# A change to a kernel

A Trainium2 kernel in raw Bass. Each change is traced through the code before it is run; then its result is given, and at the end why.

## The inputs

From the reference program:

~~~python
kernel_name = 'mk_vit_tower_d2_tok_img1024_r4_3e6fa6'
~~~

The reference program's inputs, by name, type and shape:

~~~text
x: float32 [16, 3, 112, 112]
L0_tok_W: float32 [256, 768]
L0_attn_Wq: float32 [256, 256]
L0_attn_Wk: float32 [256, 256]
L0_attn_Wv: float32 [256, 256]
L0_attn_Wb: float32 [256, 4]
L0_attn_conv_q: float32 [4, 256]
L0_attn_conv_k: float32 [4, 256]
L0_attn_conv_v: float32 [4, 256]
L0_attn_g_rms: float32 [64]
L0_attn_Wo: float32 [256, 256]
L0_attn_ln_g: float32 [256]
L0_attn_ln_b: float32 [256]
L0_ffn_wr: float32 [256, 8]
L0_ffn_br: float32 [8]
L0_ffn_w1: float32 [8, 256, 1024]
L0_ffn_b1: float32 [8, 1024]
L0_ffn_w2: float32 [8, 1024, 256]
L0_ffn_b2: float32 [8, 256]
L1_attn_norm_in_w: float32 [256]
L1_attn_conv_w: float32 [256, 1, 4]
L1_attn_conv_b: float32 [256]
L1_attn_q_w: float32 [256, 1024]
L1_attn_k_w: float32 [256, 1024]
L1_attn_v_w: float32 [256, 1024]
L1_attn_out_w: float32 [1024, 256]
L1_attn_alpha_w: float32 [256, 1024]
L1_attn_alpha_b: float32 [1024]
L1_attn_beta_w: float32 [256, 16]
L1_attn_beta_b: float32 [16]
L1_attn_head_norm_w: float32 [16, 64]
L1_attn_u1_w: float32 [256, 64]
L1_attn_u1_b: float32 [64]
L1_attn_u2_w: float32 [64, 256]
L1_attn_u2_b: float32 [256]
L1_attn_ff_norm_w: float32 [256]
L1_attn_ff_w1: float32 [256, 1024]
L1_attn_ff_w3: float32 [256, 1024]
L1_attn_ff_w2: float32 [1024, 256]
L1_ffn_w1: float32 [1024, 256]
L1_ffn_b1: float32 [1024]
L1_ffn_w2: float32 [256, 1024]
L1_ffn_b2: float32 [256]
~~~

## The kernel

This version passes the check below. Parts that the changes do not touch are left out, as marked.

~~~python
import concourse.bass as bass
from concourse import mybir
from contextlib import ExitStack
F32 = mybir.dt.float32
BF16 = mybir.dt.bfloat16
I32 = mybir.dt.int32
E4M3 = mybir.dt.float8e4
E5M10 = mybir.dt.float16
ALU = mybir.AluOpType
ACT = mybir.ActivationFunctionType
AX = mybir.AxisListType
P = 128
B, T, TP = 16, 49, 64
D, KT = 256, 2
BP, HB = B // 2, B // 2
HN = HB * T
PATCH, PK = 768, 6
E, FF, FT = 8, 1024, 8
# ... lines 19 to 24 stand in the diff
PAR, _at = {}, 0
for _name, _n in (("convq", 8), ("convk", 8), ("convv", 8), ("g_rms", 1), ("ln_g", 2), ("ln_b", 2),
                  ("norm_in", 2), ("conv_w", 8), ("conv_b", 2), ("alpha_b", 8), ("head_norm", 8),
# ... lines 28 to 31 left out
CON, _at = {}, 0
for _name, _n in (("mean", P), ("pick", 62), ("ident", P), ("tie", E), ("eps5", 1), ("eps6", 1),
                  ("ones", P), ("upto_rows", P), ("valid", 1), ("first", 1), ("second", 1), ("pad_rows", B // 2), ("sizes", 7), ("tiles", 14)):
    CON[_name] = (_at, _n)
# ... lines 36 to 42 stand in the diff
def tower(nc, patches, tok_w, qkv0_w, wo0, small_w, moe_w1, moe_w2, moe_b1, moe_b2, rows, params, consts, masks,
          qka_w, v_w, out_w, u2_w, ff_w13, ff_w2, ffn_w1, ffn_w2, out):
    ctx = ExitStack()
    with ctx:
        def sb(name, cols, dt=F32):
            return ctx.enter_context(nc.sbuf_tensor(name, [P, cols], dt))
        def sem(name):
            return ctx.enter_context(nc.semaphore(name))
# ... lines 51 to 53 left out
        small = sb("small", 2 * (4 + 8 + 16 + 64))
# ... lines 55 to 58 left out
        Y = sb("Y", KT * B * TP)[:, :].rearrange("p (k b t) -> p k b t", k=KT, b=B)
        work = sb("work", 4 * B * TP)
        WK = work[:, :].rearrange("p (s b t) -> p s b t", s=4, b=B)
        XC, SQ = WK[:, 0:2], WK[:, 2:4]
        sd = sb("sd", 2 * HN)[:, :].rearrange("p (n b t) -> p n b t", n=2, b=HB)
        ss = sb("ss", B * TP)[:, :].rearrange("p (b t) -> p b t", b=B)
        sys_cols = sb("sys_cols", 2 * 2 * 2 * BL)[:, :].rearrange("p (k c t) -> p k c t", k=2, c=2)
        root = sb("root", 2 * P)
# ... lines 67 to 77 left out
        def at(off, n):
            assert off + n <= AR, (off, n)
            return arena[:, off:off + n]
        PS = ctx.enter_context(nc.psum_tensor("PS", [P, 8, 512], F32))
        def bank(i, p=slice(0, P)):
            return PS[p, i, 0:HN].rearrange("p (b t) -> p b t", b=HB)
        def c(name):
            return con[:, CON[name][0]:CON[name][0] + CON[name][1]]
        def mask(name):
            return msk[:, MASK[name][0]:MASK[name][0] + MASK[name][1]]
        def pcol(name, j=0, p=slice(0, P)):
            return par[p, PAR[name][0] + j:PAR[name][0] + j + 1]
        def half(x, n, t0=0):
            if len(x.shape) == 3:
                return x[:, HB * n:HB * n + HB, t0:t0 + T]
            return x[:, :, HB * n:HB * n + HB, t0:t0 + T]
        def over(x, k):
            return x.unsqueeze(1).broadcast_to([x.shape[0], k] + list(x.shape[1:]))
# ... lines 96 to 123 left out
        MW1 = [w[:, 0:2048].rearrange("p (k n) -> p k n", k=KT) for w in MW]
        MW2 = [w[:, 2048:4096].rearrange("p (f n) -> p f n", f=FT) for w in MW]
# ... lines 126 to 133 stand in the diff
        NS1, TS1, TX1 = at(S0, BL * 4 * BL), at(S0 + 2500, BL * 4 * BL), at(S0 + 5000, BL * P)
        U1 = at(S0 + 8200, H1 * BP * T).rearrange("p (h b t) -> p h b t", h=H1, b=BP)
# ... lines 136 to 147 stand in the diff
        FW13 = at(S0, KT * 2 * 1024).rearrange("p (k c n) -> p k c n", k=KT, c=2)
        FW2 = at(S0 + 4096, FT * D).rearrange("p (f n) -> p f n", f=FT)
# ... lines 150 to 163 left out
        zeroed = sem("zeroed")
        fill_ready = sem("fill_ready")
        def spin(n, i):
            for _ in range(n):
                nc.tensor.matmul(PS[:, i, 0:2 * P], fill[:, 0:P], fill, start=True, stop=True)
# ... lines 169 to 229 left out
        class Delta:
# ... lines 231 to 259 left out
            def pool(self, pool):
# ... lines 261 to 265 left out
                for g in range(self.NGO):
# ... lines 267 to 271 left out
                    for k in range(2):
                        nc.gpsimd.tensor_tensor(
                            self.TX[:, t, :, k * BL:(k + 1) * BL], self.TS[:, t, :, k * BL:(k + 1) * BL],
                            sys_cols[0:self.S, 1, :, k * BL + t.start:k * BL + t.stop].rearrange("p c t -> p t c")
                            .unsqueeze(3).broadcast_to([self.S, n, 2, BL]), ALU.mult).then_inc(self.s["scaled"], 1)
                for h in range(self.nh):
                    self.wait(pool, "z_kept", h + 1)
                    w = self.W[:, :, h * DH:(h + 1) * DH]
                    nc.gpsimd.tensor_tensor(w, w, self.ZT[h % 2], ALU.subtract).then_inc(self.s["w_kept"], 1)
            @property
# ... lines 282 to 291 stand in the diff
                        self.wait(pe, "lengths", self.n_lengths)
                        nc.tensor.transpose(PS[0:self.S, 5, 0:P], beta_k[:, 0:self.S], c("ident"))
                        nc.tensor.transpose(PS[0:self.S, 5, P:2 * P], inv_k[:, 0:self.S], c("ident")) \
# ... lines 295 to 301 left out
            def dve_solve(self, dve):
                S = self.S
# ... lines 304 to 352 left out
            def pe_out(self, pe):
                S = self.S
# ... lines 355 to 364 left out
            def act_roots(self, act):
                S = self.S
# ... lines 367 to 374 stand in the diff
                self.wait(act, "turned_in", self.NGI)
                nc.scalar.activation(self.Am, self.Am, ACT.Copy, scale=c("first")).then_inc(self.s["a_masked"], 1)
# ... lines 377 to 387 left out
            def part(self, cc, n=T):
                return slice(TP * cc, TP * cc + n)
            def kept(self, eng, what, h):
# ... lines 391 to 446 left out
                def project(f):
                    self.wait(pe, "y_kept", 2 * (f + 1))
                    for u in range(4):
                        m = nc.tensor.matmul(bank(4 + u), self.OW[:, f, (u // 2) * P:(u // 2 + 1) * P],
                                             half(self.OT[:, f], u % 2), start=(f == 0), stop=(f == n - 1))
                    m.then_inc(self.s["proj_mm"], 1)
# ... lines 453 to 546 left out
        qk_sq, qk_sum, qk_done = [sem("qk0_" + x) for x in ("squared", "summed", "kept")]
# ... lines 548 to 557 left out
        gathered = [sem(f"answers_gathered{i}") for i in range(BP // 2)]
        stored = [sem(f"answers_stored{i}") for i in range(2)]
        xs_loaded = [sem(f"rows_loaded{i}") for i in range(3)]
        xt_mm, xt_kept, up_mm, gelu, down_mm, y_kept, y_turned, moe_res = [
            sem("moe_" + x) for x in ("rows_turned", "rows_kept", "up", "gelu", "down", "kept",
                                      "turned", "res")]
        ln_d = Norm(H, X, "eps5")
# ... lines 565 to 573 stand in the diff
        ow_kept = sem("ow_kept")
        rms_ff = Norm(X, None, "eps6", center=False)
        rff = sem("rms_ff_out")
        ff_mm, ff_silu, ff_g, ff_down, ff_res = [sem("ff_" + x) for x in ("mm", "silu", "gated", "down", "res")]
        ln_e = Norm(H, X, "eps5")
        wq_kept, bq_step, l_mm, l_quant, l_down, l_kept, fin = [
# ... lines 580 to 608 stand in the diff
            return nc.vector.tensor_copy(sc[:, 4], PS[:, 5, 0:BP * E].rearrange("p (b e) -> p b e", b=BP))
# ... lines 610 to 653 left out
        def _(sp):
# ... lines 655 to 683 left out
            for j in range(NT):
                sp.wait_ge(y_kept, j + 1)
                sp.dma_start(answers[j * P:(j + 1) * P, :], YS[:, j % 2]).then_inc(stored[j % 2], 16)
                if j + 3 < NT:
                    sp.wait_ge(xt_mm, j + 1)
                    load_rows(j + 3)
                if j + NW < NT:
# ... lines 691 to 697 stand in the diff
            sp.dma_start(FW13, ff_w13).then_inc(loads["ff13"], 16)
            sp.dma_start(FW2, ff_w2).then_inc(loads["ff2"], 16)
            sp.dma_start(LW1, ffn_w1).then_inc(loads["ffn1"], 16)
            sp.dma_start(LW2, ffn_w2).then_inc(loads["ffn2"], 16)
# ... lines 702 to 708 left out
        def _(pool):
            nc.gpsimd.memset(ZR, 0.0).then_inc(zeroed, 1)
            for x in (CV, KQ, VF):
                nc.gpsimd.memset(x, 0.0).then_inc(zeroed, 1)
            for x in (X, Y, ss, A0, PT0):
# ... lines 714 to 720 stand in the diff
            for b in range(BP):
# ... lines 722 to 726 left out
            for b in range(BP):
                pool.indirect_dma_start(YG[:, b], None, answers,
# ... lines 729 to 780 stand in the diff
            act.wait_ge(loads["consts"], 96)
            for u in range(4):
                act.wait_ge(tok_mm, u + 1)
                nc.scalar.activation(half(H[:, u // 2], u % 2), bank(u), ACT.Copy).then_inc(tok_kept, 1)
            ln_a.act(act)
            act.wait_ge(zeroed, 2)
# ... lines 787 to 810 left out
            for j in range(NT):
# ... lines 812 to 814 left out
                for f in range(FT):
                    if f % 4 == 0:
                        act.wait_ge(up_mm, 2 * j + f // 4 + 1)
                    nc.scalar.activation(G[:, j % 2, f], PS[:, 4 + 2 * (j % 2) + f // 4, (f % 4) * P:(f % 4 + 1) * P],
                                         ACT.Gelu, bias=MB1[j % NW][:, f:f + 1]).then_inc(gelu, 1)
            ln_d.act(act)
            rms_in.act(act, wait_on(Norm.s["done"], ln_d.vc + 2))
            for k in range(KT):
                act.wait_ge(conv1, 4 * (k + 1))
# ... lines 824 to 848 stand in the diff
                nc.scalar.activation(sd[0:DH, n], bank(5 + n, slice(0, DH)), ACT.Silu,
                                     bias=pcol("u1_b", 0, slice(0, DH))).then_inc(gate_act, 1)
            for u in range(4):
                act.wait_ge(gate_mm, 3 + u)
                nc.scalar.activation(half(Y[:, u // 2], u % 2), bank(7), ACT.Sigmoid,
                                     bias=pcol("u2_b", u // 2)).then_inc(gate_act, 1)
# ... lines 855 to 865 left out
            for f in range(FT):
# ... lines 867 to 869 left out
                nc.scalar.activation(HQ[:, f % 4].rearrange("p (n x) -> p n x", n=2),
                                     PS[:, 4 + 2 * (f % 2):6 + 2 * (f % 2), 0:HN], ACT.Relu,
                                     bias=pcol("ffn_b1", f), saturate=False).then_inc(l_quant, 1)
            act.wait_ge(bq_step, 2)
            for v in range(4):
                k, n = v // 2, v % 2
                act.wait_ge(l_down, FT + v)
                nc.scalar.activation(YQ[:, k, HB * n:HB * n + HB], bank(v), ACT.Identity,
                                     bias=pcol("ffn_b2", k)).then_inc(l_kept, 1)
        @block.tensor
        def _(pe):
# ... lines 881 to 902 left out
            pe.wait_ge(zeroed, 9)
            for b in range(BP):
                for k in range(KT):
                    m = nc.tensor.matmul(PS[:, 0, b * H0:(b + 1) * H0],
                                         X[:, k, 2 * b:2 * b + 2].rearrange("p b t -> p (b t)"), wb0[:, k],
# ... lines 908 to 919 stand in the diff
                if b >= 4:
                    pe.wait_ge(v0_kept, b - 3)
                for k in range(KT):
# ... lines 923 to 929 stand in the diff
                if u >= 2:
                    pe.wait_ge(pairs0_kept, 2 * (u - 1))
                for hd in range(2):
# ... lines 933 to 973 left out
                    m = nc.tensor.transpose(PS[:, j % 2, k * P:(k + 1) * P], XS[:, j % 3, k * P:(k + 1) * P], c("ident"))
# ... lines 975 to 1011 left out
                    m = nc.tensor.transpose(PS[:, 4 + b % 4, k * P:(k + 1) * P], YG[:, b, k * P:(k + 1) * P], c("ident"))
# ... lines 1013 to 1017 left out
            for b in range(BP):
                for k in range(KT):
                    m = nc.tensor.matmul(PS[:, 0, b * H1:(b + 1) * H1],
# ... lines 1021 to 1087 stand in the diff
                if u >= 4:
                    pe.wait_ge(v1_kept, u - 3)
                for k in range(KT):
                    m = nc.tensor.matmul(PS[:, 4 + u % 4, :], Y[:, k, 2 * b:2 * b + 2].rearrange("p b t -> p (b t)"),
# ... lines 1092 to 1109 stand in the diff
                for k in range(KT):
                    m = nc.tensor.matmul(bank(5 + n, slice(0, DH)), u1[:, k], half(X[:, k], n),
# ... lines 1112 to 1173 left out
        def _(dve):
# ... lines 1175 to 1177 left out
            dve.wait_ge(zeroed, 9)
            ln_a.dve(dve)
            taps = ("convq", "convk", "convv")
            dst0 = [KQ[:, 0, 1], KQ[:, 1, 1], KQ[:, 0, 0], KQ[:, 1, 0], VF[:, 0], VF[:, 1]]
# ... lines 1182 to 1190 stand in the diff
                nc.vector.tensor_tensor(W0[:, b].rearrange("p (h v) -> p h v", h=H0),
                                        PS[:, b % 4, 0:D].rearrange("p (h v) -> p h v", h=H0),
                                        bt.broadcast_to([P, H0, DH]), ALU.mult).then_inc(v0_kept, 1)
            for u in range(4):
                g, q_ = u // 2, u % 2
                dve.wait_ge(pairs0_mm, u + 1)
                src = PS[:, 2 * (u % 2):2 * (u % 2) + 2, 0:8 * T].rearrange("p h (b c t) -> p h b c t", b=4, c=2)
# ... lines 1198 to 1240 left out
            for n in range(2):
                rms_in.dve_invert(dve, n)
                for k in range(KT):
                    nc.vector.scalar_tensor_tensor(XP1[:, k, HB * n:HB * n + HB, 3:52], half(X[:, k], n),
                                                   pcol("norm_in", k), sd[:, n], ALU.mult, ALU.mult).then_inc(cvw, 1)
            dve.wait_ge(cvw, 5)
            for k in range(KT):
                conv(dve, Y[:, k, :, 0:T], XP1[:, k], "conv_w", TAPS * k, pcol("conv_b", k), conv1, 4 * k)
            dve.wait_ge(b1_mm, 1)
            nc.vector.tensor_tensor(beta_tok[:, :].rearrange("p (h b) -> p h b", h=H1),
# ... lines 1251 to 1257 stand in the diff
                bt = beta_tok[:, :].rearrange("p (h b) -> p h b", h=H1)[:, 8 * n:8 * n + 8, b:b + 1]
# ... lines 1259 to 1322 stand in the diff
            for u in range(4):
                k, n = u // 2, u % 2
                nc.vector.tensor_tensor(half(Y[:, k], n), half(Y[:, k], n), bank(4 + u), ALU.mult).then_inc(ow_kept, 1)
# ... lines 1326 to 1333 left out
            for f in range(FT):
                for n in range(2):
                    dve.wait_ge(ff_silu, 2 * f + n + 1)
                    g_ = G1[:, f % 3, n * HN:(n + 1) * HN]
# ... lines 1338 to 1364 left out
def _constants(np):
# ... lines 1366 to 1385 left out
    def mput(name, f, toks):
        for i in range(T):
            for s, t in enumerate(toks):
                m[i, MASK[name][0] + s] = m[TP + i, MASK[name][0] + s] = f(i, t)
# ... lines 1390 to 1398 stand in the diff
    import concourse.bacc as bacc
# ... lines 1400 to 1414 left out
    small = np.concatenate([_tiles(np, a[k], KT).reshape(P, -1) for k in
# ... lines 1416 to 1446 left out
~~~

## The check

Each version is built for the chip and then run in the instruction-level simulator with its race detector on. The run must end, and the outputs must be finite and agree with the reference within bounds. A version can fail by a data race, a semaphore race, a deadlock, NaN or inf, wrong values, a read of memory that it has not written, or a refusal by the build. The simulator fills memory that was never written with NaN and refuses most reads of bytes that still belong to an earlier tile. The race detector takes semaphore waits and drains, with what follows from them, as order. Queue order serves between TensorE's matmuls and transposes, except in the row-tile case below; on another engine it does not order a compute instruction's write after an earlier compute instruction's read, whatever the distance. It also counts as data races, when nothing orders them, two engines on one PSUM bank and 32-partition quadrant, reads included; two matmuls from different row tiles of one tiling mode into one bank and quadrant; and two Pool instructions in which different Q7 cores both read or both write the same 16 partitions, the cores being counted from each operand's start partition. A wait on an engine's compute instruction covers its earlier compute instructions. Most reads of SBUF or PSUM bytes last written under another tensor's name are refused, padding included.

## Change 1, to the kernel above

~~~diff
--- before.py
+++ after.py
@@ -19,6 +19,7 @@
 H0, H1, DH = 4, 16, 64
 TAPS = 4
 LEVELS = (1, 2, 4, 8, 16, 32)
+LAG = 3
 NT = 14
 BL = 25
 NSLOT = 24
@@ -36,7 +37,7 @@
     _at += _n
 NCON = _at
 MASK, _at = {}, 0
-for _name, _n in [("strict", T), ("upto", T), ("diag", T)] + [(f"level{h}", NSLOT) for h in LEVELS]:
+for _name, _n in [("strict", T), ("upto", T), ("diag", T)] + [(f"level{h}", NSLOT) for h in LEVELS[:4]]:
     MASK[_name] = (_at, _n)
     _at += _n
 NMASK = _at
@@ -126,8 +127,8 @@
         MB1 = [at(18592 + 8 * i, 8) for i in range(NW)]
         MB2 = [at(18592 + 8 * NW + D * i, D) for i in range(NW)]
         ZR = at(24608, NT * D)
-        A1 = at(0, H1 * BP * T).rearrange("p (h b t) -> p h b t", h=H1, b=BP)
-        PT1 = at(6272, H1 * BP * T).rearrange("p (h b t) -> p h b t", h=H1, b=BP)
+        AP1 = at(0, H1 * BP * 2 * T).rearrange("p (h b c t) -> p h b c t", h=H1, b=BP, c=2)
+        A1, PT1 = AP1[:, :, :, 0], AP1[:, :, :, 1]
         W1 = at(12544, BP * H1 * DH).rearrange("p (b n) -> p b n", b=BP)
         OT1 = at(0, FT * B * T).rearrange("p (k b t) -> p k b t", k=FT, b=B)
         S0 = 12544 + 8192
@@ -136,12 +137,10 @@
         D1 = at(S0, H1 * BP * DH).rearrange("p (h b v) -> p h b v", h=H1, b=BP)
         XP1 = at(S0, KT * B * 52).rearrange("p (k b t) -> p k b t", k=KT, b=B)
         big = B * TP
-        QB = [at(S0 + i * big, big).rearrange("p (b t) -> p b t", b=B) for i in range(2)]
-        KB = [at(S0 + (2 + i) * big, big).rearrange("p (b t) -> p b t", b=B) for i in range(2)]
-        PB = [at(S0 + (4 + i) * big, big).rearrange("p (b t) -> p b t", b=B) for i in range(2)]
-        SB = at(S0 + 6 * big, big).rearrange("p (b t) -> p b t", b=B)
-        KI = [at(S0 + (7 + i) * big, big).rearrange("p (b t) -> p b t", b=B) for i in range(2)]
-        MV = [at(S0 + 9 * big + i * 768, 768).rearrange("p (b c s) -> p b c s", b=B, c=2) for i in range(2)]
+        NSET, BT = 4, B * T
+        K_SET = [at(S0 + 4 * BT * i, BT).rearrange("p (b t) -> p b t", b=B) for i in range(NSET)]
+        KQ_SET = [at(S0 + 4 * BT * i + BT, 2 * BT).rearrange("p (c b t) -> p c b t", c=2, b=B) for i in range(NSET)]
+        DECAY_SET = [at(S0 + 4 * BT * i + 3 * BT, BT).rearrange("p (b t) -> p b t", b=B) for i in range(NSET)]
         VW = at(S0 + 10752, KT * 1024).rearrange("p (k n) -> p k n", k=KT)
         OW = at(S0 + 8200 + 6272, FT * D).rearrange("p (f n) -> p f n", f=FT)
         GW = [at(S0 + 12800 + i * KT * 3 * P, KT * 3 * P).rearrange("p (k c n) -> p k c n", k=KT, c=3) for i in range(2)]
@@ -282,10 +281,9 @@
             def n_lengths(self):
                 return 4 + (self.root_add is not None)
             def pe_in(self, pe):
-                for b in range(BP):
-                    m = nc.tensor.transpose(PS[:, 4, b * 32:(b + 1) * 32],
-                                            ss[0:32, 2 * b:2 * b + 2].rearrange("p b t -> p (b t)"),
-                                            c("ident")[0:32, 0:32])
+                for m_ in range(4):
+                    m = nc.tensor.transpose(PS[:, 4, m_ * P:(m_ + 1) * P],
+                                            ss[:, 2 * m_:2 * m_ + 2].rearrange("p b t -> p (b t)"), c("ident"))
                 m.then_inc(self.s["sums_turned"], 1)
                 for g in range(self.NGI):
                     if g == 3:
@@ -367,8 +365,8 @@
                 self.wait(act, "sums_turned", 1)
                 for i in range(2):
                     nc.scalar.activation(
-                        root[:, i * S:(i + 1) * S].rearrange("p (h b) -> p b h", h=self.nh),
-                        PS[:, 4, 0:BP * 32].rearrange("p (b k h) -> p b k h", b=BP, k=2)[:, :, i, 0:self.nh],
+                        root[:, i * S:(i + 1) * S].rearrange("p (h n m) -> p n m h", h=self.nh, n=2),
+                        PS[:, 4, :].rearrange("p (m k n h) -> p k n m h", m=4, k=2, n=2)[:, i, :, :, 0:self.nh],
                         ACT.Sqrt, bias=self.root_bias).then_inc(self.s["rooted"], 1)
             def act_out(self, act):
                 S = self.S
@@ -565,9 +563,9 @@
         rms_in = Norm(X, None, "eps6", center=False)
         cvw, conv1, silu1 = sem("conv1_in"), sem("conv1"), sem("silu1")
         b1_mm, b1_added, b1_kept, v1_mm, v1_kept = sem("beta1_mm"), sem("beta1_added"), sem("beta1_kept"), sem("v1_mm"), sem("v1_kept")
-        g_mm, g_kept, g_sq, g_sum, g_norm = [sem("g_" + x) for x in ("mm", "kept", "squared", "summed", "added")]
-        lv_mm, lv_kept, lv_dec, lv_kd, lv_qd = [sem("level_" + x) for x in ("mm", "kept", "decays", "k", "q")]
-        dg_mm = sem("diagonal_mm")
+        g_mm, g_copied, g_kept, g_sum, ss_kept = [sem("g_" + x) for x in ("mm", "copied", "kept", "summed", "sums_kept")]
+        lv_mm, lv_kept, lv_act, lv_moving, lv_keys, lv_ends, lv_first = [
+            sem("level_" + x) for x in ("mm", "kept", "kept_act", "moving", "keys", "ends", "first_keys")]
         delta1 = Delta(delta0, H1, A1, PT1, W1, U1, D1, OT1, NS1, TS1, TX1, 0.0, 1e-6, 1e-6,
                        lambda j: pcol("head_norm", j), OW)
         gate_mm, gate_act = sem("gate_mm"), sem("gate_act")
@@ -580,29 +578,63 @@
             sem("ffn_" + x) for x in ("wq", "bq", "mm", "quantized", "down", "kept", "fin")]
         def wait_on(s, v):
             return lambda eng: eng.wait_ge(s, v)
-        def second_halves(h, slots, tensors):
-            if h <= 8:
-                n = 48 // (2 * h)
-                return [(slots.rearrange("p b (n i) -> p b n i", i=h),
-                         [x[:, :, 0:48].rearrange("p b (n c i) -> p b n c i", c=2, i=h)[:, :, :, 1] for x in tensors])]
+        def blocks(x, h):
+            x = x[..., 1:T]
+            d = "p c b" if len(x.shape) == 4 else "p b"
+            return x.rearrange(f"{d} (n two i) -> {d} n two i", two=2, i=h)
+        def later(x, h):
+            if h == 32:
+                return x[..., 17:T].unsqueeze(len(x.shape) - 1)
             if h == 16:
-                return [(slots[:, :, 0:16], [x[:, :, 16:32] for x in tensors]),
-                        (slots[:, :, 16:17], [x[:, :, 48:49] for x in tensors])]
-            return [(slots[:, :, 0:17], [x[:, :, 32:49] for x in tensors])]
-        def first_halves(h, tensors):
-            if h <= 8:
-                return [[x[:, :, 0:48].rearrange("p b (n c i) -> p b n c i", c=2, i=h)[:, :, :, 0] for x in tensors]]
-            if h == 16:
-                return [[x[:, :, 0:16] for x in tensors], [x[:, :, 32:48] for x in tensors]]
-            return [[x[:, :, 0:32] for x in tensors]]
+                d = "p c b" if len(x.shape) == 4 else "p b" if len(x.shape) == 3 else "p"
+                return x[..., 1:T].rearrange(f"{d} (n i) -> {d} n i", i=16)[..., 0:3:2, :]
+            return blocks(x, h)[..., 1, :]
         def slots_of(h):
-            return NSLOT if h <= 8 else 17
+            return NSLOT if h <= 8 else 32
+        def at_step(x, tau):
+            j = tau - LAG * x
+            if 0 <= j < 7 * (FT // 2):
+                return 2 * (j // 7) + x, j % 7
+            return None
+        N_STEPS = 7 * (FT // 2) + LAG
+        unit = {}
+        for _tau in range(N_STEPS):
+            for _x in range(2):
+                if at_step(_x, _tau) is not None:
+                    unit[at_step(_x, _tau)] = len(unit)
+        order = list(unit)
+        def place_of(part):
+            return {gk: i for i, gk in enumerate([gk for gk in order if part(*gk)])}
+        kept_by_dve = place_of(lambda g, k: k <= 4)
+        kept_by_act = place_of(lambda g, k: k >= 5)
+        moving_of = {}
+        for _g, _k in order:
+            if _k == 0 or 1 <= _k <= 5:
+                moving_of[_g, _k + (_k > 0)] = len(moving_of)
+        keys_of = place_of(lambda g, k: k >= 2)
+        ends_of = place_of(lambda g, k: 2 <= k <= 5)
+        def pieces(x, tau):
+            if x == 1 and tau < LAG:
+                return [(1, 2 * tau), (1, 2 * tau + 1)]
+            gk = at_step(x, tau)
+            return [(gk[0] + 2, gk[1] - 1)] if gk is not None and gk[1] and gk[0] + 2 < FT else []
+        piece = {(0, _u): _u for _u in range(6)}
+        for _tau in range(N_STEPS):
+            for _x in range(2):
+                for _p in pieces(_x, _tau):
+                    piece[_p] = len(piece)
+        summed = {}
+        for _g, _k in order:
+            if _k == 0:
+                summed[_g] = len(summed)
         def one(x):
             return x.rearrange("e p n -> (e p) n") if len(x.shape) == 3 else \
                 x.rearrange("e p k n -> (e p) k n") if len(x.shape) == 4 else x
-        def pick(k, g):
-            o = CON["pick"][0] + 30 - 16 * k - 2 * g
+        def pick(g):
+            o = CON["pick"][0] + 30 - 2 * g
             return con[:, o:o + 32]
+        def lengths_rows(cc, n):
+            return slice(32 * (2 * cc + n), 32 * (2 * cc + n) + 32)
         def rep_b(x):
             return x.unsqueeze(1).broadcast_to([P, BP, E])
         def ranks():
@@ -691,7 +723,7 @@
                     load_expert(j + NW)
             sp.dma_start(VW, v_w).then_inc(loads["v1"], 16)
             for g in range(2, FT):
-                sp.wait_ge(g_mm, 6 * (g - 1))
+                sp.wait_ge(g_mm, piece[g - 2, 5] + 1)
                 sp.dma_start(GW[g % 2], qka_w[g]).then_inc(g_loaded[g % 2], 16)
             sp.dma_start(OW, out_w).then_inc(loads["out_w"], 16)
             delta1.wait(sp, "out_mm", H1)
@@ -714,7 +746,7 @@
                 nc.gpsimd.memset(x, 0.0).then_inc(zeroed, 1)
             pool.wait_ge(proj0, 12)
             pool.wait_ge(cleared, 16)
-            pool.wait_ge(qk_sum, 2)
+            pool.wait_ge(qk_sum, 1)
             delta0.pool(pool)
             pool.wait_ge(sc_step, N_ROUTE)
             pool.wait_ge(cleared, 16)
@@ -729,52 +761,47 @@
                                         bass.IndirectOffsetOnAxis(gather_row[:, b:b + 1], 0)) \
                     .then_inc(gathered[b // 2], 16)
             pool.wait_ge(moe_res, BP)
-            for x in (A1, PT1, KI[0], KI[1]):
-                nc.gpsimd.memset(x, 0.0).then_inc(zeroed, 1)
+            nc.gpsimd.memset(at(0, H1 * BP * 2 * T), 0.0).then_inc(zeroed, 1)
+            def first_keys(g):
+                pool.wait_ge(g_kept, piece[g, 5] + 1)
+                nc.gpsimd.tensor_tensor(KQ_SET[g % NSET][:, 0], K_SET[g % NSET], DECAY_SET[g % NSET], ALU.mult) \
+                    .then_inc(lv_first, 1)
+            def older_keys(g, k):
+                h = LEVELS[k - 1]
+                q = h // 2
+                K, ends = K_SET[g % NSET], DECAY_SET[g % NSET]
+                pool.wait_ge(lv_mm, unit[g, k - 1] + 1)
+                if k == 2:
+                    pool.wait_ge(lv_first, summed[g] + 1)
+                if k >= 3:
+                    pool.wait_ge(lv_ends, ends_of[g, k - 1] + 1)
+                    pool.wait_ge(lv_keys, keys_of[g, k - 1] + 1)
+                if h == 32:
+                    nc.gpsimd.tensor_tensor(K[:, :, 0:1], K[:, :, 0:1], ends[:, :, 16:17], ALU.mult).then_inc(lv_keys, 1)
+                    return
+                n = 2 if h == 16 else 48 // h
+                kb, eb = blocks(K, q)[:, :, 0:n], blocks(ends, q)
+                older, end = kb[:, :, :, 0], eb[:, :, 0:n, 1, q - 1:q]
+                if q == 1:
+                    older, end = older[:, :, :, 0], end[:, :, :, 0]
+                else:
+                    end = end.broadcast_to([P, B, n, q])
+                nc.gpsimd.tensor_tensor(older, older, end, ALU.mult).then_inc(lv_keys, 1)
+                if k == 2:
+                    pool.wait_ge(lv_moving, moving_of[g, 0] + 1)
+                pool.wait_ge(lv_keys, keys_of[g, k] + 1)
+                e0, e1 = eb[:, :, :, 0, q - 1], eb[:, :, :, 1, q - 1]
+                nc.gpsimd.tensor_tensor(e1, e1, e0, ALU.mult).then_inc(lv_ends, 1)
             pool.wait_ge(silu1, 2)
-            for g in range(FT):
-                PBg = PB[g % 2]
-                u0 = len(LEVELS) * g
-                if g:
-                    pool.wait_ge(lv_kd, u0)
-                d0 = 11 * g
-                nc.gpsimd.memset(SB[:, :, 0:T], 1.0).then_inc(lv_dec, 1)
-                for l, h in enumerate(LEVELS):
-                    if l:
-                        pool.wait_ge(lv_kd, u0 + l)
-                        pool.wait_ge(lv_qd, u0 + l)
-                        pool.wait_ge(lv_dec, d0 + 2 * l - 1)
-                        q = h // 2
-                        n = 48 // h
-                        pv = PBg[:, :, 0:n * h].rearrange("p b (n c i) -> p b n c i", c=2, i=q)
-                        sv = SB[:, :, 0:n * h].rearrange("p b (n c i) -> p b n c i", c=2, i=q)
-                        if q == 1:
-                            nc.gpsimd.tensor_tensor(sv[:, :, :, 0, 0], sv[:, :, :, 0, 0], pv[:, :, :, 1, 0], ALU.mult) \
-                                .then_inc(lv_dec, 1)
-                        else:
-                            nc.gpsimd.tensor_tensor(sv[:, :, :, 0], sv[:, :, :, 0],
-                                                    pv[:, :, :, 1, q - 1:q].broadcast_to([P, B, n, q]),
-                                                    ALU.mult).then_inc(lv_dec, 1)
-                        pool.wait_ge(lv_dec, d0 + 2 * l)
-                        if q == 1:
-                            m = nc.gpsimd.tensor_tensor(pv[:, :, :, 1, 0], pv[:, :, :, 1, 0], pv[:, :, :, 0, 0], ALU.mult)
-                        else:
-                            m = nc.gpsimd.tensor_tensor(pv[:, :, :, 1], pv[:, :, :, 1],
-                                                        pv[:, :, :, 0, q - 1:q].broadcast_to([P, B, n, q]), ALU.mult)
-                        if h == 32:
-                            m = nc.gpsimd.tensor_tensor(PBg[:, :, 48:49], PBg[:, :, 48:49],
-                                                        PBg[:, :, 47:48], ALU.mult)
-                        m.then_inc(lv_dec, 1)
-                        pool.wait_ge(lv_dec, d0 + 2 * l + 1)
-                    else:
-                        pool.wait_ge(g_kept, 6 * (g + 1))
-                    if u0 + l >= 2:
-                        pool.wait_ge(lv_mm, 2 * (u0 + l - 1))
-                    for (o, s_) in second_halves(h, MV[l % 2][:, :, 1], (QB[g % 2], PBg)):
-                        m = nc.gpsimd.tensor_tensor(o, s_[0], s_[1], ALU.mult)
-                    m.then_inc(lv_qd, 1)
-            pool.wait_ge(lv_mm, 2 * (len(LEVELS) * FT))
-            pool.wait_ge(dg_mm, FT)
+            for tau in range(N_STEPS):
+                for x in range(2):
+                    if at_step(x, tau) is not None:
+                        g, k = at_step(x, tau)
+                        if k == 0:
+                            first_keys(g)
+                        if 1 <= k <= 5:
+                            older_keys(g, k + 1)
+            pool.wait_ge(lv_mm, len(order))
             delta1.pool(pool)
         @block.scalar
         def _(act):
@@ -824,25 +851,48 @@
                 nc.scalar.activation(Y[:, k, :, 0:T], Y[:, k, :, 0:T], ACT.Silu).then_inc(silu1, 1)
             act.wait_ge(b1_added, 1)
             nc.scalar.activation(beta_tok[:, :], beta_tok[:, :], ACT.Sigmoid).then_inc(b1_kept, 1)
-            for g in range(FT):
-                if g >= 2:
-                    act.wait_ge(lv_mm, 2 * (len(LEVELS) * (g - 1)))
-                    act.wait_ge(lv_kd, len(LEVELS) * (g - 1))
-                    act.wait_ge(lv_qd, len(LEVELS) * (g - 1))
-                    act.wait_ge(dg_mm, g - 1)
-                for u in range(6):
-                    cc, n = u // 2, u % 2
-                    dst = (QB, KB, PB)[cc][g % 2]
-                    act.wait_ge(g_mm, 6 * g + u + 1)
-                    if cc < 2:
-                        nc.scalar.activation(half(dst, n), bank(u % 4), ACT.Copy).then_inc(g_kept, 1)
-                        act.wait_ge(g_kept, 6 * g + u + 1)
-                        if g:
-                            act.wait_ge(g_sum, 2 * g)
-                        nc.scalar.activation(half(WK[:, cc], n), half(dst, n), ACT.Square).then_inc(g_sq, 1)
+            def keep_piece(g, u):
+                cc, n = u // 2, u % 2
+                dst = (KQ_SET[g % NSET][:, 1], K_SET[g % NSET], DECAY_SET[g % NSET])[cc]
+                src = bank(piece[g, u] % 3)
+                if u == 0:
+                    if g >= NSET:
+                        act.wait_ge(lv_mm, unit[g - NSET, 6] + 1)
+                    if g == NSET - 1:
+                        act.wait_ge(v1_mm, 2 * BP)
+                    if g >= 2:
+                        act.wait_ge(g_sum, summed[g - 2] + 1)
+                act.wait_ge(g_mm, piece[g, u] + 1)
+                if cc < 2:
+                    nc.scalar.activation(half(dst, n), src, ACT.Copy).then_inc(g_copied, 1)
+                    nc.scalar.activation(half(WK[:, 2 * (g % 2) + cc], n), src, ACT.Square).then_inc(g_kept, 1)
+                else:
+                    nc.scalar.activation(half(dst, n), src, ACT.Sigmoid, bias=pcol("alpha_b", g)).then_inc(g_kept, 1)
+            def keep_level(g, k):
+                pb = 4 + 2 * (g % 2)
+                act.wait_ge(lv_mm, unit[g, k] + 1)
+                src = PS[:, pb:pb + 2, :].rearrange("p h (m s) -> p h m s", s=32)
+                dst = AP1[:, 2 * g:2 * g + 2].rearrange("p h b c t -> p h (b c) t")
+                for cc in range(2):
+                    o = TP * cc
+                    if k == 6:
+                        m = nc.scalar.activation(dst[o:o + 17, :, :, 17:T], src[o:o + 17], ACT.Copy)
                     else:
-                        nc.scalar.activation(half(dst, n), bank(u % 4), ACT.Sigmoid,
-                                             bias=pcol("alpha_b", g)).then_inc(g_kept, 1)
+                        nc.scalar.activation(dst[o:o + 1, :, :, 1:17], src[o:o + 1, :, :, 0:16], ACT.Copy)
+                        m = nc.scalar.activation(dst[o:o + 33, :, :, 33:T], src[o:o + 33, :, :, 16:32], ACT.Copy)
+                m.then_inc(lv_act, 1)
+            for u in range(6):
+                keep_piece(0, u)
+            for tau in range(N_STEPS):
+                for x in range(2):
+                    if at_step(x, tau) is not None:
+                        g, k = at_step(x, tau)
+                        if k == 6:
+                            act.wait_ge(lv_act, kept_by_act[g, 5] + 1)
+                        if k >= 5:
+                            keep_level(g, k)
+                    for g, u in pieces(x, tau):
+                        keep_piece(g, u)
             delta1.act_roots(act)
             for n in range(2):
                 act.wait_ge(gate_mm, n + 1)
@@ -908,12 +958,13 @@
                                          start=(k == 0), stop=(k == KT - 1))
             m.then_inc(beta0_mm, 1)
             pe.wait_ge(proj0_kept, 12)
-            for n in range(2):
-                for j in range(4):
-                    pe.wait_ge(qk_sq, j + 1)
-                    m = nc.tensor.matmul(bank(4 + n, slice(0, 32)), pick(j // 2, j % 2), half(WK[:, j], n),
-                                         start=(j == 0), stop=(j == 3))
-                m.then_inc(qk_sum, 1)
+            pe.wait_ge(qk_sq, 4)
+            for g in range(2):
+                for cc in range(2):
+                    for n in range(2):
+                        m = nc.tensor.matmul(bank(4, lengths_rows(cc, n)), pick(g), half(WK[:, 2 * cc + g], n),
+                                             start=(g == 0), stop=(g == 1))
+            m.then_inc(qk_sum, 1)
             pe.wait_ge(silu0, 6)
             pe.wait_ge(beta0_kept, 1)
             for b in range(BP):
@@ -923,7 +974,7 @@
                     m = nc.tensor.transpose(PS[:, b % 4, k * P:(k + 1) * P],
                                             VF[:, k, 2 * b:2 * b + 2].rearrange("p b t -> p (b t)"), c("ident"))
                 m.then_inc(v0_turned, 1)
-            pe.wait_ge(qk_done, 2)
+            pe.wait_ge(qk_done, 1)
             pe.wait_ge(v0_kept, 8)
             for u in range(4):
                 g, q_ = u // 2, u % 2
@@ -1021,67 +1072,55 @@
                                          Y[:, k, 2 * b:2 * b + 2].rearrange("p b t -> p (b t)"), wb1[:, k],
                                          start=(k == 0), stop=(k == KT - 1))
             m.then_inc(b1_mm, 1)
-            def project(g, us=range(6)):
+            def project(g, u):
+                i = piece[g, u]
                 pe.wait_ge(g_loaded[g % 2], 16 * (g // 2 + 1))
-                for u in us:
-                    if g and u < 4:
-                        pe.wait_ge(g_norm, 2 * g)
-                    if u >= 4:
-                        pe.wait_ge(g_kept, 6 * g + u - 3)
-                    for k in range(KT):
-                        m = nc.tensor.matmul(bank(u % 4), GW[g % 2][:, k, u // 2], half(Y[:, k], u % 2),
-                                             start=(k == 0), stop=(k == KT - 1))
-                    m.then_inc(g_mm, 1)
-            def lengths(g, ns=range(2)):
-                pe.wait_ge(g_kept, 6 * (g + 1))
-                for n in ns:
-                    for cc in range(2):
-                        pe.wait_ge(g_sq, 4 * g + 2 * cc + n + 1)
-                        m = nc.tensor.matmul(bank(2 + n, slice(0, 32)), pick(cc, g), half(WK[:, cc], n),
-                                             start=(cc == 0), stop=(cc == 1))
-                    m.then_inc(g_sum, 1)
-            def level(g, l, between):
-                h, u = LEVELS[l], len(LEVELS) * g + l
-                ns = slots_of(h)
-                pe.wait_ge(lv_kd, u + 1)
-                pe.wait_ge(lv_qd, u + 1)
-                if u + g >= 2:
-                    pe.wait_ge(lv_kept, u + g - 1)
-                pb = 4 + 2 * ((u + g) % 2)
+                if i >= 3:
+                    pe.wait_ge(g_kept, i - 2)
+                for k in range(KT):
+                    m = nc.tensor.matmul(bank(i % 3), GW[g % 2][:, k, u // 2], half(Y[:, k], u % 2),
+                                         start=(k == 0), stop=(k == KT - 1))
+                m.then_inc(g_mm, 1)
+            def lengths(g):
+                pe.wait_ge(g_kept, piece[g, 3] + 1)
+                for cc in range(2):
+                    for n in range(2):
+                        m = nc.tensor.matmul(bank(3, lengths_rows(cc, n)), pick(g), half(WK[:, 2 * (g % 2) + cc], n),
+                                             start=(summed[g] == 0), stop=(summed[g] == FT - 1))
+                m.then_inc(g_sum, 1)
+            def small(g, k):
+                K, moving = K_SET[g % NSET], KQ_SET[g % NSET]
+                pb = 4 + 2 * (g % 2)
+                if k == 0:
+                    pe.wait_ge(g_kept, piece[g, 3] + 1)
+                    if g >= 2:
+                        pe.wait_ge(lv_act, kept_by_act[g - 2, 6] + 1)
+                elif k == 1:
+                    pe.wait_ge(lv_first, summed[g] + 1)
+                    pe.wait_ge(lv_moving, moving_of[g, 0] + 1)
+                else:
+                    pe.wait_ge(lv_moving, moving_of[g, k] + 1)
+                    pe.wait_ge(lv_keys, keys_of[g, k] + 1)
+                if 1 <= k <= 5:
+                    pe.wait_ge(lv_kept, kept_by_dve[g, k - 1] + 1)
+                if k == 6:
+                    pe.wait_ge(lv_act, kept_by_act[g, 5] + 1)
+                ns = T if k == 0 else 2 * slots_of(LEVELS[k - 1])
                 for pair in range(BP):
                     for hd in range(2):
                         r = slice(DH * hd, DH * hd + DH)
                         for b in (2 * pair, 2 * pair + 1):
-                            m = nc.tensor.matmul(
-                                PS[TP * (b % 2):TP * (b % 2) + T, pb + hd, pair * 2 * ns:(pair + 1) * 2 * ns],
-                                (KB[g % 2] if l == 0 else KI[l % 2])[r, b, 0:T], MV[l % 2][r, b, :, 0:ns],
-                                start=True, stop=True)
-                m.then_inc(lv_mm, 2)
-                for hd in range(2):
-                    if g + 1 == FT:
-                        spin(2, 0)
-                    elif between[hd] is not None:
-                        between[hd](g + 1)
-                    elif l >= 4:
-                        pe.wait_ge(g_kept, 6 * (g + 2))
-                        spin(2, 0)
-                    elif l == 1:
-                        spin(2, 3)
-            def diagonal(g):
-                u = len(LEVELS) * (g + 1) + g
-                if u >= 2:
-                    pe.wait_ge(lv_kept, u - 1)
-                pb = 4 + 2 * (u % 2)
-                for pair in range(BP):
-                    for hd in range(2):
-                        r = slice(DH * hd, DH * hd + DH)
-                        for b in (2 * pair, 2 * pair + 1):
-                            m = nc.tensor.matmul(
-                                PS[TP * (b % 2):TP * (b % 2) + T, pb + hd, pair * T:(pair + 1) * T],
-                                KB[g % 2][r, b, 0:T], QB[g % 2][r, b, 0:T], start=True, stop=True)
-                m.then_inc(dg_mm, 1)
+                            o = PS[TP * (b % 2):TP * (b % 2) + T, pb + hd, pair * ns:(pair + 1) * ns]
+                            if k == 0:
+                                v = moving[r, 1, b, :]
+                            else:
+                                v = later(moving[r, :, b], LEVELS[k - 1])
+                                o = o.rearrange("p (c n i) -> p c n i", c=2, n=v.shape[2])
+                            m = nc.tensor.matmul(o, K[r, b, :], v, start=True, stop=True)
+                m.then_inc(lv_mm, 1)
             pe.wait_ge(b1_added, 1)
-            project(0)
+            for u in range(6):
+                project(0, u)
             pe.wait_ge(loads["v1"], 16)
             for u in range(2 * BP):
                 b, n = u // 2, u % 2
@@ -1092,18 +1131,21 @@
                                          VW[:, k, n * 512:(n + 1) * 512], start=(k == 0), stop=(k == KT - 1))
                 m.then_inc(v1_mm, 1)
             pe.wait_ge(v1_kept, 2 * BP)
-            lengths(0)
-            between = ((lambda g: project(g, (0,)), lambda g: project(g, (1,))),
-                       (lambda g: project(g, (2,)), None),
-                       (lambda g: project(g, (3,)), lambda g: project(g, (4,))),
-                       (lambda g: project(g, (5,)), None),
-                       (None, lambda g: lengths(g, (0,))),
-                       (None, lambda g: lengths(g, (1,))))
-            for g in range(FT):
-                for l in range(len(LEVELS)):
-                    level(g, l, between[l])
-                diagonal(g)
-            pe.wait_ge(lv_kept, 7 * FT)
+            for tau in range(N_STEPS):
+                for x in range(2):
+                    if at_step(x, tau) is not None:
+                        g, k = at_step(x, tau)
+                        if k == 0:
+                            lengths(g)
+                        small(g, k)
+                    for g, u in pieces(x, tau):
+                        project(g, u)
+                    if tau >= 7 * (FT // 2 - 1) + LAG:
+                        pe.wait_ge(g_kept, len(piece))
+                        spin(4, 0)
+            pe.wait_ge(lv_kept, len(kept_by_dve))
+            pe.wait_ge(lv_act, len(kept_by_act))
+            pe.wait_ge(ss_kept, 1)
             delta1.pe_in(pe)
             delta1.wait(pe, "lengths", delta1.n_lengths + 1)
             for n in range(2):
@@ -1182,9 +1224,8 @@
             for j in range(6):
                 dve.wait_ge(proj0_kept, 2 * (j + 1))
                 conv(dve, dst0[j][:, :, 0:T], CV[:, j], taps[j // 2], TAPS * (j % 2), None, conv0, 4 * j)
-            for n in range(2):
-                dve.wait_ge(qk_sum, n + 1)
-                nc.vector.tensor_copy(half(ss[0:32], n), bank(4 + n, slice(0, 32))).then_inc(qk_done, 1)
+            dve.wait_ge(qk_sum, 1)
+            nc.vector.tensor_copy(ss[:, 0:HB, 0:T], bank(4)).then_inc(qk_done, 1)
             for b in range(BP):
                 dve.wait_ge(v0_turned, b + 1)
                 bt = beta_tok[:, 0:H0 * BP].rearrange("p (h b) -> p h b", h=H0)[:, :, b:b + 1]
@@ -1251,7 +1292,7 @@
                                     PS[:, 0, 0:P].rearrange("p (b h) -> p h b", h=H1),
                                     bb_rows.unsqueeze(2).broadcast_to([P, H1, BP]), ALU.add).then_inc(b1_added, 1)
             dve.wait_ge(b1_kept, 1)
-            dve.wait_ge(zeroed, 13)
+            dve.wait_ge(zeroed, 10)
             for u in range(2 * BP):
                 b, n = u // 2, u % 2
                 dve.wait_ge(v1_mm, u + 1)
@@ -1259,64 +1300,61 @@
                 nc.vector.tensor_tensor(W1[:, b, n * 512:(n + 1) * 512].rearrange("p (h v) -> p h v", h=8),
                                         PS[:, 4 + u % 4, :].rearrange("p (h v) -> p h v", h=8),
                                         bt.broadcast_to([P, 8, DH]), ALU.mult).then_inc(v1_kept, 1)
-            def add_lengths(g):
-                for n in range(2):
-                    dve.wait_ge(g_sum, 2 * g + n + 1)
-                    if g:
-                        dve.wait_ge(g_norm, 2 * g - 1 + n)
-                    x = half(ss[0:32], n)
-                    if g:
-                        nc.vector.tensor_tensor(x, x, bank(2 + n, slice(0, 32)), ALU.add).then_inc(g_norm, 1)
-                    else:
-                        nc.vector.tensor_copy(x, bank(2 + n, slice(0, 32))).then_inc(g_norm, 1)
-            def products(g, l):
-                h, u = LEVELS[l], len(LEVELS) * g + l
-                dve.wait_ge(lv_dec, 11 * g + 2 * l + 1)
-                if u >= 2:
-                    dve.wait_ge(lv_mm, 2 * (u - 1))
-                if l == 0:
-                    dve.wait_ge(g_kept, 6 * (g + 1))
-                else:
-                    for s_ in first_halves(h, (KI[l % 2], KB[g % 2], SB)):
-                        nc.vector.tensor_tensor(s_[0], s_[1], s_[2], ALU.mult)
-                for (o, s_) in second_halves(h, MV[l % 2][:, :, 0], (KB[g % 2], PB[g % 2])):
-                    m = nc.vector.tensor_tensor(o, s_[0], s_[1], ALU.mult)
-                m.then_inc(lv_kd, 1)
-            def keep_level(g, l):
-                h, u = LEVELS[l], len(LEVELS) * g + l
-                ns = slots_of(h)
-                dve.wait_ge(lv_mm, 2 * (u + 1))
-                if u + g:
-                    dve.wait_ge(lv_kept, u + g)
-                pb = 4 + 2 * ((u + g) % 2)
-                for cc, dst in enumerate((A1, PT1)):
-                    for hd in range(2):
-                        src = PS[:, pb + hd, 0:8 * 2 * ns].rearrange("p (b c s) -> p b c s", b=BP, c=2)[:, :, cc]
-                        mk = mask(f"level{h}").unsqueeze(1).broadcast_to([P, BP, NSLOT])
-                        d = dst[:, 2 * g + hd]
-                        for (o, s_), (mo, _) in zip(second_halves(h, src, (d,)), second_halves(h, mk, (d,))):
-                            m = nc.vector.copy_predicated(s_[0], mo, o)
-                m.then_inc(lv_kept, 1)
             def keep_diagonal(g):
-                u = len(LEVELS) * (g + 1) + g
-                dve.wait_ge(dg_mm, g + 1)
-                dve.wait_ge(lv_kept, u)
-                pb = 4 + 2 * (u % 2)
+                pb = 4 + 2 * (g % 2)
+                dve.wait_ge(lv_mm, unit[g, 0] + 1)
                 src = PS[:, pb:pb + 2, 0:HN].rearrange("p h (b t) -> p h b t", b=BP)
                 mk = mask("diag").unsqueeze(1).unsqueeze(1).broadcast_to([P, 2, BP, T])
                 nc.vector.copy_predicated(PT1[:, 2 * g:2 * g + 2], mk, src).then_inc(lv_kept, 1)
-            add_lengths(0)
-            products(0, 0)
-            for g in range(FT):
-                for l in range(len(LEVELS)):
-                    if l + 1 < len(LEVELS):
-                        products(g, l + 1)
-                    elif g + 1 < FT:
-                        products(g + 1, 0)
-                    keep_level(g, l)
-                if g + 1 < FT:
-                    add_lengths(g + 1)
-                keep_diagonal(g)
+            def keep_level(g, k):
+                pb, h = 4 + 2 * (g % 2), LEVELS[k - 1]
+                dve.wait_ge(lv_mm, unit[g, k] + 1)
+                for hd in range(2):
+                    src = PS[:, pb + hd, 0:16 * NSLOT].rearrange("p (m n i) -> p m n i", m=16, i=h)
+                    mk = mask(f"level{h}").rearrange("p (n i) -> p n i", i=h).unsqueeze(1).broadcast_to([P, 16, NSLOT // h, h])
+                    dst = blocks(AP1[:, 2 * g + hd].rearrange("p b c t -> p (b c) t"), h)[:, :, :, 1]
+                    m = nc.vector.copy_predicated(dst, mk, src)
+                m.then_inc(lv_kept, 1)
+            def first_queries(g):
+                dve.wait_ge(g_kept, piece[g, 5] + 1)
+                q_ = KQ_SET[g % NSET][:, 1]
+                nc.vector.tensor_tensor(q_, q_, DECAY_SET[g % NSET], ALU.mult).then_inc(lv_moving, 1)
+            def later_moving(g, k):
+                h = LEVELS[k - 1]
+                q = h // 2
+                moving, ends = KQ_SET[g % NSET], DECAY_SET[g % NSET]
+                dve.wait_ge(lv_mm, unit[g, k - 1] + 1)
+                if k >= 3:
+                    dve.wait_ge(lv_ends, ends_of[g, k - 1] + 1)
+                if h == 32:
+                    v = moving[:, :, :, 33:T].rearrange("p c b i -> p (c b) i")
+                    end = over(ends[:, :, 32:33].broadcast_to([P, B, 16]), 2)
+                    v = v.rearrange("p (c b) i -> p c b i", c=2)
+                elif q == 1:
+                    v = blocks(moving, 1)[:, :, :, :, 1, 0]
+                    end = over(blocks(ends, 1)[:, :, :, 0, 0], 2)
+                else:
+                    for cc in range(2):
+                        v = blocks(moving[:, cc], q)[:, :, :, 1]
+                        end = blocks(ends, q)[:, :, :, 0, q - 1:q].broadcast_to([P, B, 48 // h, q])
+                        m = nc.vector.tensor_tensor(v, v, end, ALU.mult)
+                    m.then_inc(lv_moving, 1)
+                    return
+                nc.vector.tensor_tensor(v, v, end, ALU.mult).then_inc(lv_moving, 1)
+            for tau in range(N_STEPS):
+                for x in range(2):
+                    if at_step(x, tau) is None:
+                        continue
+                    g, k = at_step(x, tau)
+                    if k == 0:
+                        keep_diagonal(g)
+                        first_queries(g)
+                    elif k <= 4:
+                        keep_level(g, k)
+                    if 1 <= k <= 5:
+                        later_moving(g, k + 1)
+            dve.wait_ge(g_sum, FT)
+            nc.vector.tensor_copy(ss[:, 0:HB, 0:T], bank(3)).then_inc(ss_kept, 1)
             delta1.dve_solve(dve)
             delta1.dve_apply(dve)
             delta1.wait(dve, "proj_mm", H1 // 2)
@@ -1390,9 +1428,9 @@
     mput("strict", lambda i, t: i < t, range(T))
     mput("upto", lambda i, t: i <= t, range(T))
     mput("diag", lambda i, t: i == t, range(T))
-    for h in LEVELS:
-        toks = [t for t in range(48 if h <= 8 else T) if t // h % 2]
-        mput(f"level{h}", lambda i, t: i // (2 * h) == t // (2 * h) and i // h % 2 == 0, toks)
+    for h in LEVELS[:4]:
+        toks = [t for t in range(1, T) if (t - 1) // h % 2]
+        mput(f"level{h}", lambda i, t: i > 0 and (i - 1) // (2 * h) == (t - 1) // (2 * h) and (i - 1) // h % 2 == 0, toks)
     return c, m
 def kernel(**inputs):
     import numpy as np
~~~

### Trace

1. Hunks in order.
- `LAG`; `LEVELS[:4]` masks.
- A1 and PT1 interleave in `AP1`.
- QB/KB/PB/SB/KI/MV become four sets K/KQ/DECAY.
- `pe_in` and `act_roots` take a 128-row `ss`.
- New semaphores replace `g_norm`, `lv_kd`, `lv_qd`, `lv_dec` and `dg_mm`.
- Schedule tables are added: `unit`, `piece`, `keys_of`, `moving_of` and others.
- SP's `GW` wait, Pool's `qk_sum` wait, `zeroed` (13 to 10) and Pool's key loop change.
- ACT, PE and DVE level loops are rewritten; lengths accumulate in PSUM bank 3.

2. Space. BT is 16*49 = 784, so a set is 3136 columns and four end at S0+12544, below GW at S0+12800. GW ends at S0+14336, below OW at S0+14472. VW (S0+10752 to S0+12800) overlaps set 3. Does ACT write set 3 while PE still reads VW? `if g == NSET - 1: act.wait_ge(v1_mm, 2 * BP)` stands before Q of group 3, and Pool's write there waits `g_kept`. XP1 covers S0 to S0+1664; ACT's writes and Pool's follow `silu1`, hence `conv1`. Closed.

3. Schedule. `N_STEPS` is 31. x=0 runs g=0,2,4,6 from tau 0; x=1 runs g=1,3,5,7 from tau 3. Units number 56. Pieces 0..5 are group 0; group 1 goes two a step at tau 0..2; group 2 goes at tau 1..6; the last, (7,5), falls at tau 23. That makes 48, and PE and ACT visit them in the same order. Pool makes key k+1 at step k while `keys_of` ranks by step k. Both streams shift by one step, so the ranks agree; `moving_of` is built in DVE's order directly.

4. Projection banks. Piece i uses bank i%3 and waits `g_kept >= i-2`, which is piece i-3 kept. The increment sits on ACT's second read (Square), so it covers the Copy. `spin(4, 0)` from tau 24 waits for all 48. WK slots 2*(g%2)+cc are rewritten only after `g_sum` of g-2. `GW[g%2]` is reloaded after `piece[g-2, 5] + 1`. Closed.

5. Level banks. Groups g and g+2 share 4+2*(g%2). k=0 waits `kept_by_act[g - 2, 6]`, k=1..5 wait `lv_kept` of k-1, and k=6 waits ACT's k=5. The first uses follow `v1_kept` 16. The two row tiles (hd) write different banks, so the Trainium skill's PSUM rule on row tiles in one bank is kept. Level columns are 8*48 = 384 for h<=8 and 8*64 = 512 above, within a bank.

6. Set hazards on Pool, where queue order does not cover a write after a read. k=2 overwrites K: it waits PE's unit (g,1) and `lv_first`, which covers `first_keys` reading K. The `e1` write waits `lv_keys` for the preceding read of `end`, and at k=2 also `lv_moving` for DVE's read of DECAY. Later DVE reads up to k=5 use only `e0`; at k=3, relative columns 1 mod 4 are read while Pool writes 3 mod 4. DVE's k>=3 read waits `lv_ends` of k-1. Reuse by g+4 waits `unit[g - NSET, 6]`, which rests on the last key and moving products. The h=32 return leaves no ends increment, and `ends_of` stops at 5. Closed.

7. DVE writes on `moving`. The diagonal matmul reads raw Q; `first_queries` follows `keep_diagonal`, which waits that matmul. Each `later_moving` waits the matmul of k-1. Column 0 of `moving` comes from Pool, and PE's k=1 waited on `lv_first`, so the chain through `lv_mm` orders it.

8. Values. Tokens 1..48 form blocks; h=1..8 settle within 16. At k=5, row 0 feeds queries 1..16 and rows 0..32 feed 33..48. At k=6, rows 0..16 overwrite 17..48, after ACT's own `lv_act` wait. Key decay: K[0] is scaled by `ends[16]`; keys 1..16 already reach token 16; queries 33..48 take `ends[32]`. All pairs are covered, with no wrong decay found. Mask columns number 24, and (t-1) matches `blocks`. ACT's 17- or 33-row reads stay within the 49 written rows.

9. Lengths. Each (cc, n) writes its own 32-row quadrant of bank 3; start on `summed==0`, the first group. The skill has `first_mm` clear bits per bank and quadrant, so the four groups in one bank do not disturb each other, and no other matmul printed in the loop uses bank 3. DVE copies all 128 rows after `g_sum` 8, and `pe_in` waits `ss_kept`. The transposed column is 128m+32(2cc+n)+h, and pair 4n+m matches root's "(h n m)". Padding t=49..63 is in the earlier memset of `ss`. delta0 uses bank 4 in the same form, with `qk_sum` and `qk_done` both 1.

10. AP1. The single memset covers 12544 columns, the old A1 and PT1 together, and gives `zeroed` 10. Does OT1 at 0 now overrun PT1? OT1 slice f covers 784f..784f+783, exactly head f of AP1. Heads 2f and 2f+1 write that slice, and head f is not later than 2f. In head order PT1[f] has been consumed by then. The keeping lines are left out, so only the address argument is available; it shows no overlap ahead of use.

11. Deadlock. At tau 1, PE's unit (0,1) needs `first_keys(0)` and `first_queries(0)`, which need pieces 0..5 and, for the latter, the diagonal kept. At tau 4, unit (0,4) needs tau 3 products, which need unit (0,3). At tau 7, unit (2,0) needs ACT's keep of (0,6), issued at tau 6. At tau 8, piece (4,0) needs unit (0,6) and sum 2, issued at tau 7. At tau 11, (5,0) needs unit (1,6), at tau 9. At tau 30, only x=1's unit (7,6) remains. Every wait points back.

12. Legality. Free dims are at most three for the vector forms; no Pool operand lies in PSUM; the 32-row outputs start at 0, 32, 64 and 96. `def small` hides the tensor `small` only inside the PE function, whose printed lines use views such as `wb0`.

13. No fault stands. The riskiest access is Pool's in-place update of K and of the ends in DECAY beside DVE and PE readers; `pool.wait_ge(lv_mm, unit[g, k - 1] + 1)` with the `lv_keys`, `lv_first` and `lv_moving` waits closes it. The left-out uses of strided A1 and PT1 keep some doubt. The forecast is a pass.

Verdict before the run: it passes the check (chance of passing: 80 in 100).

### Result

The version passed the check.

## Why change 1 passed

A near version deadlocked:

~~~text
DeadlockException: Deadlock detected!
simulate(): machine quiescent with 22 timeline(s) still parked — deadlock:
  core 0 I-1448: parked on SemWait { wait: SyncWait { sync_type: semaphore, id: 209, ant_name: Some("g_mm"), wait_mode: sem_ge_imm, wait_value: Some(46), wait_reg: None }, receive_overhead_ns: 8 }
  core 0 I-491: parked on SemWait { wait: SyncWait { sync_type: semaphore, id: 148, ant_name: Some("delta_out_mm"), wait_mode: sem_ge_imm, wait_value: Some(20), wait_reg: None }, receive_overhead_ns: 0 }
[cut]
~~~

From that version to this one:

~~~diff
--- before.py
+++ after.py
@@ -1141,5 +1141,5 @@
                     for g, u in pieces(x, tau):
                         project(g, u)
-                    if not pieces(x, tau) and tau >= 7 * (FT // 2 - 1):
+                    if tau >= 7 * (FT // 2 - 1) + LAG:
                         pe.wait_ge(g_kept, len(piece))
                         spin(4, 0)
~~~

The easiest place to break is PE's filler wait, `pe.wait_ge(g_kept, len(piece))`, because PE itself issues the projections whose copies raise `g_kept`. `len(piece)` is 48. Group 7's six pieces are issued by stream x=1 at tau 18 to 23, after x=0 in each step. The passing line, `if tau >= 7 * (FT // 2 - 1) + LAG:`, first fires at tau 24. Every projection is then ahead of the wait in PE's stream.

The near version tested `not pieces(x, tau) and tau >= 7 * (FT // 2 - 1)`, which is tau 21. There x=0 is at unit (6,0), and k=0 gives no pieces, so PE waits for 48. Pieces (7,3), (7,4) and (7,5) are still behind it, so only 45 have been issued. ACT's keep of (7,3), piece 45, needs `g_mm` at 46. The message shows exactly that wait, at I-1448. ACT cannot raise `g_kept` past 45, and PE cannot pass 48.

I-491, parked on `delta_out_mm` at 20, is likely SP's `delta1.wait(sp, "out_mm", H1)`, 4 plus 16 heads, stuck downstream.

The deciding rule comes from the code: a wait must not need increments that depend on later instructions of the same engine's stream. The message confirms it.

On a chip. No chip run of this version is shown, and a pass in the simulator leaves that open.

The trace in hindsight. The forecast was right. Steps 3 and 4 together decided it: step 3 puts the last piece, (7,5), at tau 23, and step 4 has the `spin(4, 0)` wait for all 48 begin at tau 24. Step 11, the deadlock step, did not return to that wait. Step 10 rested on left-out lines for the order in which AP1 heads are consumed before OT1 is written; the pass settles that doubt for the simulator only. It likewise settles, in the simulator, the doubt in step 13 about the left-out uses of strided A1 and PT1.

To carry over. When a software-pipelined loop adds a wait for a full count on the engine that issues the producers, find the iteration of the last producer over all interleaved streams and check that the guard first fires after it, not merely when one stream has run dry.
